# Attention phase: separate completion semaphores for the q and k bf16 parts staged through DRAM

A Trainium2 kernel in raw Bass, reviewed for correctness before it was run.

## The reference

~~~python
import numpy as np
import jax
import jax.numpy as jnp
def _softmax(x, axis=-1):
    return jax.nn.softmax(x, axis=axis)
def _gelu(x):
    return jax.nn.gelu(x, approximate=True)
def _silu(x):
    return jax.nn.silu(x)
def _sigmoid(x):
    return jax.nn.sigmoid(x)
def _layernorm(x, axis=-1, eps=1e-05):
    m = jnp.mean(x, axis=axis, keepdims=True)
    v = jnp.var(x, axis=axis, keepdims=True)
    return (x - m) / jnp.sqrt(v + eps)
def _scatter_add(tgt, idx, src, axis=0):
    return tgt.at[idx].add(src)
def _segment_sum(src, seg, n):
    return jax.ops.segment_sum(src, seg, n)
kernel_name = 'mk_recurrent_d2_jaxref_r8_782e93'
def setup_inputs(seed: int=0):
    np.random.seed(seed)
    _w = jnp.asarray
    def _L0_attn_setup():
        import jax, jax.numpy as jnp
        import numpy as np
        NUM_HEAD = 16
        SCALE = 8.0
        LN_EPS = 1e-05
        key = jax.random.key(seed)
        ks = jax.random.split(key, 9)
        B, S, D = (4, 256, 128)
        s = 1.0 / np.sqrt(D)
        return {'x': jax.random.normal(ks[0], (B, S, D), dtype=jnp.float32), 'Wq': jax.random.normal(ks[1], (D, D), dtype=jnp.float32) * s, 'bq': jax.random.normal(ks[2], (D,), dtype=jnp.float32) * 0.01, 'Wk': jax.random.normal(ks[3], (D, D), dtype=jnp.float32) * s, 'bk': jax.random.normal(ks[4], (D,), dtype=jnp.float32) * 0.01, 'Wv': jax.random.normal(ks[5], (D, D), dtype=jnp.float32) * s, 'bv': jax.random.normal(ks[6], (D,), dtype=jnp.float32) * 0.01, 'Wf': jax.random.normal(ks[7], (D, D), dtype=jnp.float32) * s, 'bf': jax.random.normal(ks[8], (D,), dtype=jnp.float32) * 0.01}
    _L0_attn_in = _L0_attn_setup()
    def _L0_ffn_setup():
        import jax, jax.numpy as jnp
        import numpy as np
        TOP_K = 8
        key = jax.random.key(seed)
        ks = jax.random.split(key, 6)
        B, S, D, F, E = (2, 128, 128, 64, 64)
        x = jax.random.normal(ks[0], (B, S, D), dtype=jnp.float32)
        centroids = jax.random.normal(ks[1], (E, D), dtype=jnp.float32) * 0.05
        expert_biases = jnp.zeros((E,), dtype=jnp.float32)
        Ws_up = jax.random.normal(ks[2], (D, F), dtype=jnp.float32) / np.sqrt(D)
        Ws_down = jax.random.normal(ks[3], (F, D), dtype=jnp.float32) / np.sqrt(F)
        W_up = jax.random.normal(ks[4], (E, D, F), dtype=jnp.float32) / np.sqrt(D)
        W_down = jax.random.normal(ks[5], (E, F, D), dtype=jnp.float32) / np.sqrt(F)
        return {'x': x, 'centroids': centroids, 'expert_biases': expert_biases, 'Ws_up': Ws_up, 'Ws_down': Ws_down, 'W_up': W_up, 'W_down': W_down}
    _L0_ffn_in = _L0_ffn_setup()
    def _L1_attn_setup():
        import jax, jax.numpy as jnp
        import numpy as np
        LN_EPS = 1e-05
        def _layer_norm(c, ln_w, ln_b):
            mu = jnp.mean(c, axis=-1, keepdims=True)
            var = jnp.mean(jnp.square(c - mu), axis=-1, keepdims=True)
            return (c - mu) * jax.lax.rsqrt(var + LN_EPS) * ln_w + ln_b
        key = jax.random.key(seed)
        k_x, k_w, k_b, k_g, k_beta = jax.random.split(key, 5)
        B, S, D, H = (8, 256, 128, 128)
        x = jax.random.normal(k_x, (B, S, D), dtype=jnp.float32)
        W = jax.random.normal(k_w, (4 * H, D), dtype=jnp.float32) * (1.0 / np.sqrt(D))
        b = jax.random.normal(k_b, (4 * H,), dtype=jnp.float32) * 0.01
        ln_w = jnp.ones((H,), dtype=jnp.float32) + 0.01 * jax.random.normal(k_g, (H,), dtype=jnp.float32)
        ln_b = 0.01 * jax.random.normal(k_beta, (H,), dtype=jnp.float32)
        return {'x': x, 'W': W, 'b': b, 'ln_w': ln_w, 'ln_b': ln_b}
    _L1_attn_in = _L1_attn_setup()
    def _L1_ffn_setup():
        import jax, jax.numpy as jnp
        import numpy as np
        NUM_EXPERTS = 8
        TOP_K = 2
        CAP_RATIO = 1.25
        INIT_STD = 0.02
        key = jax.random.key(seed)
        k1, k2, k3, k4 = jax.random.split(key, 4)
        B, T, H, F = (4, 256, 128, 512)
        x = jax.random.normal(k1, (B, T, H), jnp.float32)
        router_w = jax.random.normal(k2, (NUM_EXPERTS, H), jnp.float32) * INIT_STD
        w1 = jax.random.normal(k3, (NUM_EXPERTS, H, F), jnp.float32) * INIT_STD
        w2 = jax.random.normal(k4, (NUM_EXPERTS, F, H), jnp.float32) * INIT_STD
        return {'x': x, 'router_w': router_w, 'w1': w1, 'w2': w2}
    _L1_ffn_in = _L1_ffn_setup()
    _d = {'L0_attn_x': _L0_attn_in['x'], 'L0_attn_Wq': _L0_attn_in['Wq'], 'L0_attn_bq': _L0_attn_in['bq'], 'L0_attn_Wk': _L0_attn_in['Wk'], 'L0_attn_bk': _L0_attn_in['bk'], 'L0_attn_Wv': _L0_attn_in['Wv'], 'L0_attn_bv': _L0_attn_in['bv'], 'L0_attn_Wf': _L0_attn_in['Wf'], 'L0_attn_bf': _L0_attn_in['bf'], 'L0_ffn_centroids': _L0_ffn_in['centroids'], 'L0_ffn_expert_biases': _L0_ffn_in['expert_biases'], 'L0_ffn_Ws_up': _L0_ffn_in['Ws_up'], 'L0_ffn_Ws_down': _L0_ffn_in['Ws_down'], 'L0_ffn_W_up': _L0_ffn_in['W_up'], 'L0_ffn_W_down': _L0_ffn_in['W_down'], 'L1_attn_W': _L1_attn_in['W'], 'L1_attn_b': _L1_attn_in['b'], 'L1_attn_ln_w': _L1_attn_in['ln_w'], 'L1_attn_ln_b': _L1_attn_in['ln_b'], 'L1_ffn_router_w': _L1_ffn_in['router_w'], 'L1_ffn_w1': _L1_ffn_in['w1'], 'L1_ffn_w2': _L1_ffn_in['w2']}
    _x0 = _d['L0_attn_x']
    _d['L0_attn_x'] = jax.random.normal(jax.random.fold_in(jax.random.key(seed), 1), (8, 512, 128), dtype=_x0.dtype)
    del _x0
    return _d
def reference(L0_attn_x, L0_attn_Wq, L0_attn_bq, L0_attn_Wk, L0_attn_bk, L0_attn_Wv, L0_attn_bv, L0_attn_Wf, L0_attn_bf, L0_ffn_centroids, L0_ffn_expert_biases, L0_ffn_Ws_up, L0_ffn_Ws_down, L0_ffn_W_up, L0_ffn_W_down, L1_attn_W, L1_attn_b, L1_attn_ln_w, L1_attn_ln_b, L1_ffn_router_w, L1_ffn_w1, L1_ffn_w2):
    def _L0_attn_ref(x, Wq, bq, Wk, bk, Wv, bv, Wf, bf):
        import jax, jax.numpy as jnp
        import numpy as np
        NUM_HEAD = 16
        SCALE = 8.0
        LN_EPS = 1e-05
        B, S, D = x.shape
        d = D // NUM_HEAD
        q = x @ Wq + bq
        k = x @ Wk + bk
        v = x @ Wv + bv
        q = q.reshape(B * NUM_HEAD, -1, d)
        k = k.reshape(B * NUM_HEAD, -1, d)
        v = v.reshape(B * NUM_HEAD, -1, d)
        attn = jax.nn.softmax(jnp.einsum('bqd,bkd->bqk', q, k) * SCALE, axis=-1)
        ctx = jnp.einsum('bqk,bkd->bqd', attn, v).reshape(B, S, D)
        ctx = ctx + x
        mu = jnp.mean(ctx, axis=-1, keepdims=True)
        var = jnp.var(ctx, axis=-1, keepdims=True)
        ctx = (ctx - mu) * jax.lax.rsqrt(var + LN_EPS)
        return ctx @ Wf + bf
    def _L0_ffn_ref(x, centroids, expert_biases, Ws_up, Ws_down, W_up, W_down):
        import jax, jax.numpy as jnp
        import numpy as np
        TOP_K = 8
        B, S, D = x.shape
        E = centroids.shape[0]
        T = B * S
        xf = x.reshape(T, D)
        shared = jax.nn.silu(xf @ Ws_up) @ Ws_down
        aff = xf @ centroids.T
        biased = aff + expert_biases
        _, idx = jax.lax.top_k(biased, TOP_K)
        sel = jnp.take_along_axis(aff, idx, axis=1)
        w = jax.nn.sigmoid(sel)
        w = w / (jnp.sum(w, axis=-1, keepdims=True) + 1e-08)
        cw = jnp.zeros((T, E), dtype=x.dtype).at[jnp.arange(T)[:, None], idx].add(w)
        h = jax.nn.silu(jnp.einsum('td,edf->etf', xf, W_up))
        y = jnp.einsum('etf,efd->etd', h, W_down)
        routed = jnp.einsum('etd,te->td', y, cw)
        return (shared + routed).reshape(B, S, D)
    def _L1_attn_ref(x, W, b, ln_w, ln_b):
        import jax, jax.numpy as jnp
        import numpy as np
        LN_EPS = 1e-05
        def _layer_norm(c, ln_w, ln_b):
            mu = jnp.mean(c, axis=-1, keepdims=True)
            var = jnp.mean(jnp.square(c - mu), axis=-1, keepdims=True)
            return (c - mu) * jax.lax.rsqrt(var + LN_EPS) * ln_w + ln_b
        B, S, D = x.shape
        H = W.shape[0] // 4
        gates = jnp.einsum('bsd,gd->bsg', x, W) + b
        f, i, o, z_raw = jnp.split(gates, 4, axis=-1)
        f = jax.nn.sigmoid(f)
        i = jax.nn.sigmoid(i)
        o = jax.nn.sigmoid(o)
        z = jnp.tanh(z_raw)
        def step(c, fioz_t):
            f_t, i_t, o_t, z_t = fioz_t
            c = f_t * c + i_t * z_t
            h = o_t * jnp.tanh(_layer_norm(c, ln_w, ln_b))
            return (c, h)
        c0 = jnp.zeros((B, H), dtype=x.dtype)
        fs = jnp.swapaxes(f, 0, 1)
        is_ = jnp.swapaxes(i, 0, 1)
        os_ = jnp.swapaxes(o, 0, 1)
        zs = jnp.swapaxes(z, 0, 1)
        _, h_seq = jax.lax.scan(step, c0, (fs, is_, os_, zs))
        return jnp.swapaxes(h_seq, 0, 1)
    def _L1_ffn_ref(x, router_w, w1, w2):
        import jax, jax.numpy as jnp
        import numpy as np
        NUM_EXPERTS = 8
        TOP_K = 2
        CAP_RATIO = 1.25
        INIT_STD = 0.02
        B, T, H = x.shape
        E, K = (NUM_EXPERTS, TOP_K)
        xf = x.reshape(-1, H)
        N = xf.shape[0]
        P = N * K
        capacity = int(CAP_RATio * N * K / E) + 1 if False else int(CAP_RATIO * N * K / E) + 1
        logits = xf @ router_w.T
        probs = jax.nn.softmax(logits, axis=-1)
        k_probs, k_idx = jax.lax.top_k(probs, K)
        k_probs = k_probs / jnp.sum(k_probs, axis=-1, keepdims=True)
        flat_e = k_idx.reshape(-1)
        onehot = jax.nn.one_hot(flat_e, E, dtype=jnp.int32)
        rank = jnp.take_along_axis(jnp.cumsum(onehot, axis=0) - 1, flat_e[:, None], axis=1)[:, 0]
        keep = rank < capacity
        slot = jnp.minimum(rank, capacity - 1)
        token_id = jnp.arange(P) // K
        dispatched = jnp.where(keep[:, None], xf[token_id], 0.0)
        buf = jnp.zeros((E, capacity, H), x.dtype).at[flat_e, slot].add(dispatched)
        h = jax.nn.silu(jnp.einsum('ech,ehf->ecf', buf, w1))
        out_buf = jnp.einsum('ecf,efh->ech', h, w2)
        pair_out = out_buf[flat_e, slot] * keep[:, None].astype(x.dtype)
        combined = jnp.sum(pair_out.reshape(N, K, H) * k_probs[..., None], axis=1)
        return combined.reshape(B, T, H) + x
    x = L0_attn_x
    xn = _layernorm(x, axis=-1)
    s = _L0_attn_ref(xn, L0_attn_Wq, L0_attn_bq, L0_attn_Wk, L0_attn_bk, L0_attn_Wv, L0_attn_bv, L0_attn_Wf, L0_attn_bf)
    g = _silu(_L0_ffn_ref(xn, L0_ffn_centroids, L0_ffn_expert_biases, L0_ffn_Ws_up, L0_ffn_Ws_down, L0_ffn_W_up, L0_ffn_W_down))
    x = x + s * g
    xn = _layernorm(x, axis=-1)
    s = _L1_attn_ref(xn, L1_attn_W, L1_attn_b, L1_attn_ln_w, L1_attn_ln_b)
    g = _silu(_L1_ffn_ref(xn, L1_ffn_router_w, L1_ffn_w1, L1_ffn_w2))
    x = x + s * g
    return x
_drawn_inputs = setup_inputs
def setup_inputs(seed=0):
    import zlib
    import numpy as np
    out = dict(_drawn_inputs(seed))
    spreads = {'L0_ffn_expert_biases': (0.0, 0.1)}
    factors = {'L0_attn_bq': 5.465,
     'L0_attn_bk': 5.38,
     'L0_attn_bv': 8.0,
     'L0_attn_bf': 8.0,
     'L1_attn_b': 8.0,
     'L1_attn_ln_w': 200.0,
     'L1_attn_ln_b': 78.047,
     'L1_ffn_router_w': 8.0,
     'L1_ffn_w1': 7.916,
     'L1_ffn_w2': 7.879}
    for name, (base, spread) in spreads.items():
        noise = np.random.default_rng([zlib.crc32(name.encode()), seed]).standard_normal(out[name].shape)
        drawn = base * np.exp(spread * noise) if base else spread * noise
        out[name] = jnp.asarray(drawn.astype(out[name].dtype))
    for name, factor in factors.items():
        out[name] = (out[name] * factor).astype(out[name].dtype)
    return out
~~~

## The kernel before

This version failed with a semaphore race:

~~~text
SemaphoreRace: SP (I-165) waits for semaphore $119 a_parts_out >= 144, which can be met by SP (I-139) (incremented it to 112), SP (I-140) (incremented it to 128), SP (I-141) (incremented it to 144) and also by SP (I-144) (incremented it to 160), SP (I-145) (incremented it to 176), SP (I-146) (incremented it to 192): on hardware the wait may pass after either.
~~~

Parts that the change does not touch are left out, as marked.

~~~python
import numpy as np
import concourse.bass as bass
from concourse import mybir
from contextlib import ExitStack
ALU = mybir.AluOpType
ACT = mybir.ActivationFunctionType
AX = mybir.AxisListType
F32 = mybir.dt.float32
BF16 = mybir.dt.bfloat16
F16 = mybir.dt.float16
P = 128
D = 128
BATCH, SEQ = 8, 512
NTOK = BATCH * SEQ
TOK = 512
TILES = TOK // P
PASSES = BATCH // 2
CH, DH = 16, 8
GT = 32
NG = P // GT
KT = CH * GT // P
SCALE = 8.0
LN_EPS = 1e-5
E0, K0 = 64, 8
E1, K1 = 8, 2
CAPACITY = int(1.25 * NTOK * K1 / E1) + 1
UNITS = 32
WS = 64.0
TERMS = [(a, b) for a in range(3) for b in range(3)]
ROWS = DH * len(TERMS)
MROW = 96
KROWS = MROW + 2
# ... lines 33 to 58 left out
def attention_phase(nc, io, scratch, ident, identh, consts_ready, sel, sel_built):
    with ExitStack() as ctx:
        def sb(name, shape, dt=F32):
            return ctx.enter_context(nc.sbuf_tensor(name, shape, dt))
        def sem(name):
            return ctx.enter_context(nc.semaphore(name))
        wq, wk, wv, wf = (sb(f"a_w{n}", [P, D]) for n in "qkvf")
        bf = sb("a_bf", [P, 1])
        brow = [sb(f"a_b{n}row", [1, D]) for n in "qk"]
        onerow = sb("a_onerow", [1, P])
        bv = sb("a_bv", [P, KT, DH])
        cent = sb("a_cent", [P, E0])
        ebias = sb("a_ebias", [P, E0])
        xin = [sb(f"a_xin{p}", [P, TILES, D]) for p in range(2)]
        xn = [sb(f"a_xn{p}", [P, TILES, D]) for p in range(2)]
        stats = sb("a_stats", [P, TILES, 6])
        meanvar = sb("a_meanvar", [P, TILES, 2])
        rstd = sb("a_rstd", [P, TILES, 1])
        vareps = sb("a_vareps", [P, TILES, 1])
        cvareps = sb("a_cvareps", [P, 1])
        neghalf = sb("a_neghalf", [P, TILES])
        xnT = sb("a_xnT", [P, TOK])
        xh = sb("a_xh", [P, TOK], F16)
        xl = sb("a_xl", [P, TOK], F16)
        full = [sb(f"a_{n}32", [P, TOK]) for n in "qk"]
        rest = [sb(f"a_{n}rest", [P, TOK]) for n in "qk"]
        parts = [sb(f"a_{n}parts", [P, 3, TOK], BF16) for n in "qk"]
        stack = [[sb(f"a_{n}stack{p}", [KROWS, TILES, NG, CH * GT], BF16) for p in range(2)] for n in "qk"]
        vtmp = sb("a_vtmp", [P, TOK // GT, KT, DH])
        vst = [sb(f"a_vst{p}", [P, TOK // GT, KT, 32]) for p in range(2)]
        probs = sb("a_probs", [P, 2, NG, 512])
        mx = [sb(f"a_mx{p}", [P, NG, KT]) for p in range(2)]
        zeros = sb("a_zeros", [P, TOK])
        ones = sb("a_ones", [P, 2 * TOK], BF16)
        mneg = sb("a_mneg", [P, 2, NG * KT], BF16)
        mT = sb("a_mT", [P, GT], BF16)
        oT = sb("a_oT", [P, CH, 32])
        rden = sb("a_rden", [P, CH, 1])
        ctx_sb = sb("a_ctx", [P, D])
        res = sb("a_res", [P, D])
        xkeep = sb("a_xkeep", [P, TILES, D])
        cstats = sb("a_cstats", [P, 6])
        cmv = sb("a_cmv", [P, 2])
        crstd = sb("a_crstd", [P, 1])
        cn = sb("a_cn", [P, D])
        cT = sb("a_cT", [P, TOK])
        sT = sb("a_sT", [P, TOK])
        aff = sb("a_aff", [P, TILES, E0])
        biased = sb("a_biased", [P, TILES, E0])
        best = sb("a_best", [P, TILES, 8])
        dropped = sb("a_dropped", [P, TILES, E0])
        mask = sb("a_mask", [P, TILES, E0])
        esig = sb("a_esig", [P, TILES, E0])
        wsel = sb("a_wsel", [P, TILES, E0])
        wsum = sb("a_wsum", [P, TILES, 1])
        wsume = sb("a_wsume", [P, TILES, 1])
        wrec = sb("a_wrec", [P, TILES, 1])
        cw = sb("a_cw", [P, TILES, E0])
        cwhl = sb("a_cwhl", [P, TILES, 2, E0], F16)
        cwT = sb("a_cwT", [P, TOK], F16)
        score = ctx.enter_context(nc.psum_tensor("a_score", [P, 2, 512], F32))
        mxps = ctx.enter_context(nc.psum_tensor("a_mxps", [P, 2, 2, 512], F32))
        ops = ctx.enter_context(nc.psum_tensor("a_ops", [P, 512], F32))
        misc = ctx.enter_context(nc.psum_tensor("a_misc", [P, 512], F32))
        misch = misc[:].bitcast(F16)
        w_in = sem("a_w_in")
        x_in = [sem(f"a_x_in{p}") for p in range(2)]
        ln_eps, c_eps = sem("a_ln_eps"), sem("a_c_eps")
        ln_stats, ln_aggr, ln_rstd = sem("a_ln_stats"), sem("a_ln_aggr"), sem("a_ln_rstd")
        xn_ready = sem("a_xn_ready")
        misc_full, misc_free = sem("a_misc_full"), sem("a_misc_free")
        first_part, split, xsplit = sem("a_first_part"), sem("a_split"), sem("a_xsplit")
        x_out = sem("a_x_out")
        qk_in = [sem(f"a_qk_in{p}") for p in range(2)]
        parts_out = sem("a_parts_out")
        small = sem("a_small")
        init = [sem(f"a_init{p}") for p in range(2)]
        vinit = [sem(f"a_vinit{p}") for p in range(2)]
        v_ready = sem("a_v_ready")
        score_full, exp_done = sem("a_score_full"), sem("a_exp_done")
        mx_full, mx_done = sem("a_mx_full"), sem("a_mx_done")
        mneg_done, mT_done = sem("a_mneg_done"), sem("a_mT_done")
        m_in = sem("a_m_in")
        pv_done = sem("a_pv_done")
        o_out, den_done = sem("a_o_out"), sem("a_den_done")
        kept = sem("a_kept")
        ctx_done, res_done = sem("a_ctx_done"), sem("a_res_done")
        c_stats, c_aggr, c_rstd, cn_done = (sem(f"a_c_{n}") for n in ("stats", "aggr", "rstd", "norm"))
        s_out = sem("a_s_out")
        biased_done, best_done, drop_done = sem("a_biased"), sem("a_best_done"), sem("a_drop_done")
        esig_done, pool_r, dve_r = sem("a_esig_done"), sem("a_pool_router"), sem("a_dve_router")
        cw_out = sem("a_cw_out")
        W_LOADS = 4 + 3 + NG + 2
        STACK_LOADS = 2 * len(TERMS)
        EARLY = ("xnT", "q", "k")
        MID = ["V", "logits", "cn3p", "sTp", "xnT", "cn0", "q", "k", "cn1", "cwT", "cn2"]
        FIRST = [x for x in MID if x not in ("cn3p", "sTp")]
        SIXTH = [x for x in MID if x not in EARLY]
        START = [("xnT", 0), ("q", 0), ("k", 0), ("V", 0), ("logits", 0), ("xnT", 1), ("q", 1), ("k", 1), ("cwT", 0)]
        LAST = ["cn3p", "sTp", "cn0", "cn1", "cn2", "cn3", "sT"]
        OFFSET = len(START) + len(FIRST) - len(MID)
        def misc_use(s, name):
            if isinstance(s, str):
                return START.index((name, int(s[-1])))
            if s.first():
                return len(START) + FIRST.index(name)
            if s.last():
                return OFFSET + len(MID) * (BATCH - 2) + len(SIXTH) + LAST.index(name)
            return s.at(len(MID), OFFSET + (SIXTH if s.ending() else MID).index(name))
        SLOTS = {(0, 2): ["V"], (0, 3): ["logits"], (1, 0): ["cn3p"], (1, 1): ["sTp"], (1, 3): ["xnT"],
                 (2, 0): ["cn0"], (2, 1): ["q"], (2, 2): ["k"], (2, 3): ["cn1"], (3, 1): ["cwT"], (3, 3): ["cn2"]}
        def slot(s, tau, kt):
            names = SLOTS.get((tau, kt), [])
            skip = ("cn3p", "sTp") if s.first() else ()
            if s.ending():
                skip = EARLY + ("V", "logits", "cwT") if s.last() else EARLY
            return [x for x in names if x not in skip]
        def prepared(s, name):
            return s.after_next() if name in EARLY else s.next()
        def mx_pairs(s, tau, kt):
            ahead = tau + 1 if kt == 0 else tau + 2
            js = ((6, 7), (0, 1), (2, 3), (4, 5))[kt]
            if s.last() and ahead > TILES - 1:
                return []
            return [(ahead, j) for j in js]
        def period(f):
            def body(i):
                for p in range(2):
                    for tau in range(TILES):
                        f(Stage(i, p), tau)
            return body
        NONE, SECOND = Stage(0, 0), Stage(0, 1)
        PRE, PRE2 = "pre0", "pre1"
        block = ctx.enter_context(nc.Block())
        @block.sync
        def _(sp):
            x_t = io["x"].rearrange("(n p) d -> p n d", p=P)
            def load_x(s):
                apart(sp)
                sp.dma_start(xin[s.p][:], x_t[:, bass.ds(s.i * (2 * TILES) + s.p * TILES, TILES), :]
                             ).then_inc(x_in[s.p], 16)
            def constant_rows(p):
                sp.wait_ge(small, 4)
                reps = TILES * CH * GT * NG // (2 * TOK)
                for side in range(2):
                    sp.dma_start(stack[side][p][ROWS:MROW].rearrange("r n g x -> r (n g x)").rearrange(
                        "r (k x) -> r k x", k=reps), zeros[ROWS:MROW].bitcast(BF16).unsqueeze(1).broadcast_to(
                        [MROW - ROWS, reps, 2 * TOK])).then_inc(init[p], 16)
                sp.dma_start(stack[1][p][MROW:KROWS].rearrange("r n g x -> r (n g x)").rearrange(
                    "r (k x) -> r k x", k=reps), ones[MROW:KROWS].unsqueeze(1).broadcast_to(
                    [KROWS - MROW, reps, 2 * TOK])).then_inc(init[p], 16)
            def parts_to_dram(n, side):
                if not (isinstance(n.i, int) and n.i == 0):
                    sp.wait_ge(qk_in[n.p], n.own(16 * STACK_LOADS, 0))
                    apart(sp)
                sp.wait_ge(split, n.at(6, 3 * side + 3))
                apart(sp)
                for a in range(3):
                    sp.dma_start(scratch["parts"][n.p, side, a].rearrange("n p x -> p n x"),
                                 parts[side][:, a, :].rearrange("p (n x) -> p n x", n=TILES)
                                 ).then_inc(parts_out, 16)
            def stack_in(n, side, which=range(3)):
                sp.wait_ge(parts_out, n.at(96, 48 * side + 48))
                for a in which:
                    there = scratch["parts"][n.p, side, a].rearrange("n (g j k) x -> j (n g) (k x)", g=NG, j=DH)
                    for b in range(3):
                        r = DH * (3 * b + a if side else 3 * a + b)
                        sp.dma_start(stack[side][n.p][r:r + DH].rearrange("j n g x -> j (n g) x"), there
                                     ).then_inc(qk_in[n.p], 16)
            def x_parts_out(n):
                sp.wait_ge(xsplit, n.at(2, 2))
                apart(sp)
                sp.dma_start(scratch["xh0"][:, n.tokens()], xh[:]).then_inc(x_out, 16)
                sp.dma_start(scratch["xl0"][:, n.tokens()], xl[:]).then_inc(x_out, 16)
            def max_rows(s, tau):
                where, at = (s if tau < TILES else s.next()), tau % TILES
                sp.wait_ge(mT_done, s.at(TILES, tau + 1))
                apart(sp)
                for q in range(CH // KT):
                    sp.dma_start(stack[0][where.p][MROW:KROWS, at].rearrange(
                        "a g (k q t) -> a (g k) q t", k=KT, t=GT)[:, :, q, :], mT[GT * q:GT * q + GT]
                        ).then_inc(m_in, 16)
            def cw_store(s, n):
                sp.wait_ge(misc_free, misc_use(s, "cwT") + 1)
                apart(sp)
                sp.dma_start(scratch["cw0"][:, n.tokens()], cwT[:]).then_inc(cw_out, 16)
            def s_store(s, name, prev):
                sp.wait_ge(misc_free, misc_use(s, name) + 1)
                apart(sp)
                sp.dma_start(scratch["s0"][:, prev], sT[:]).then_inc(s_out, 16)
            load_x(Stage(0, 0))
            for dst, src in ((wq, "wq"), (wk, "wk"), (wv, "wv"), (wf, "wf"), (brow[0], "bq"), (brow[1], "bk"), (bf, "bf"),
                             (cent, "cent")):
                sp.dma_start(dst[:], io[src]).then_inc(w_in, 16)
            sp.dma_start(ebias[:], io["ebias"].broadcast_to([P, E0])).then_inc(w_in, 16)
            for cq in range(NG):
                sp.dma_start(bv[GT * cq:GT * cq + GT, :, :],
                             io["bv"].rearrange("o (k c j) -> o k c j", c=4, j=DH)[:, :, cq, :]
                             .broadcast_to([GT, KT, DH])).then_inc(w_in, 16)
            load_x(Stage(0, 1))
            constant_rows(0)
            parts_to_dram(NONE, 0)
            sp.wait_ge(init[0], 16 * 3)
            stack_in(NONE, 0, (0,))
            parts_to_dram(NONE, 1)
            stack_in(NONE, 0, (1, 2))
            stack_in(NONE, 1)
            constant_rows(1)
            x_parts_out(NONE)
            for side in range(2):
                parts_to_dram(SECOND, side)
            x_parts_out(SECOND)
            cw_store(PRE, NONE)
            max_rows(NONE, 0)
            def step(s, tau):
                n, m = s.next(), s.after_next()
                more, further = not s.last(), not s.ending()
                if tau == 0 and further:
                    sp.wait_ge(xn_ready, s.at(TILES, TILES))
                    load_x(m)
                if tau == 0 and more:
                    if not s.first():
                        sp.wait_ge(score_full, s.at(64, 0))
                    else:
                        sp.wait_ge(init[1], 16 * 3)
                    stack_in(n, 0)
                if more or tau < TILES - 1:
                    max_rows(s, tau + 1)
                if tau == 0 and more:
                    stack_in(n, 1)
                if tau == 3 and further:
                    for side in range(2):
                        parts_to_dram(m, side)
                    x_parts_out(m)
                if tau == 1 and not s.first():
                    prev = bass.ds(s.i * (2 * TOK) + (s.p - 1) * TOK, TOK)
                    s_store(s, "sTp", prev)
                if tau == 3 and more:
                    cw_store(s, n)
            passes(sp, period(step))
            s_store(Stage(PASSES - 1, 1), "sT", slice(NTOK - TOK, NTOK))
            sp.wait_ge(s_out, 16 * BATCH)
            sp.wait_ge(cw_out, 16 * BATCH)
            sp.wait_ge(x_out, 32 * BATCH)
        @block.gpsimd
        def _(pool):
            def inverse_std(n):
                pool.wait_ge(ln_eps, n.at(1, 1))
                pool.tensor_tensor(rstd[:], vareps[:], neghalf[:, 0:TILES].unsqueeze(2), ALU.pow
                                   ).then_inc(ln_rstd, 1)
            def split3(s, n, side):
                pool.wait_ge(first_part, n.at(2, side + 1))
                if not n.first():
                    pool.wait_ge(parts_out, n.at(96, 0))
                f, r, pt, base = full[side], rest[side], parts[side], 3 * side
                pool.tensor_tensor(r[:], f[:], pt[:, 0, :], ALU.subtract).then_inc(split, 1)
                pool.wait_ge(split, n.at(6, base + 1))
                pool.tensor_tensor(pt[:, 1, :], r[:], zeros[:], ALU.add).then_inc(split, 1)
                pool.wait_ge(split, n.at(6, base + 2))
                pool.tensor_tensor(pt[:, 2, :], r[:], pt[:, 1, :], ALU.subtract).then_inc(split, 1)
            def split_x(s, n):
                pool.wait_ge(misc_free, misc_use(s, "xnT") + 1)
                if not n.first():
                    pool.wait_ge(x_out, n.at(32, 0))
                pool.tensor_tensor(xh[:], xnT[:], zeros[:], ALU.add).then_inc(xsplit, 1)
                pool.wait_ge(xsplit, n.at(2, 1))
                pool.tensor_tensor(xl[:], xnT[:], xh[:], ALU.subtract).then_inc(xsplit, 1)
            def values(s, n):
                pool.wait_ge(misc_free, misc_use(s, "V") + 1)
                if isinstance(s, str):
                    pool.wait_ge(vinit[0], 2)
                elif not s.first():
                    pool.wait_ge(pv_done, s.at(16, 0))
                else:
                    pool.wait_ge(vinit[1], 2)
                pool.tensor_tensor(vst[n.p][:, :, :, 0:DH], vtmp[:],
                                   bv[:].unsqueeze(1).broadcast_to([P, TOK // GT, KT, DH]), ALU.add
                                   ).then_inc(v_ready, 1)
            def router_bias(s, n):
                pool.wait_ge(misc_free, misc_use(s, "logits") + 1)
                pool.tensor_tensor(biased[:], aff[:], ebias[:].unsqueeze(1).broadcast_to([P, TILES, E0]),
                                   ALU.add).then_inc(biased_done, 1)
            def router_weights(s, n):
                pool.wait_ge(dve_r, n.at(5, 5))
                pool.tensor_tensor(cw[:], wsel[:], wrec[:].broadcast_to([P, TILES, E0]), ALU.mult
                                   ).then_inc(pool_r, 1)
                pool.wait_ge(pool_r, n.at(3, 1))
                pool.tensor_tensor(cwhl[:, :, 0, :], cw[:], zeros[:, 0:TILES * E0].rearrange(
                    "p (t e) -> p t e", t=TILES), ALU.add).then_inc(pool_r, 1)
                pool.wait_ge(pool_r, n.at(3, 2))
                pool.tensor_tensor(cwhl[:, :, 1, :], cw[:], cwhl[:, :, 0, :], ALU.subtract).then_inc(pool_r, 1)
            def context(s, tau):
                pool.wait_ge(den_done, s.at(TILES, tau + 1))
                pool.tensor_tensor(ctx_sb[:].rearrange("p (c j) -> p c j", c=CH), oT[:, :, 0:DH],
                                   rden[:].broadcast_to([P, CH, DH]), ALU.mult).then_inc(ctx_done, 1)
                pool.wait_ge(ctx_done, s.at(TILES, tau + 1))
                pool.wait_ge(kept, s.at(1, 1))
                pool.tensor_tensor(res[:], ctx_sb[:], xkeep[:, tau, :], ALU.add).then_inc(res_done, 1)
            def context_norm(s, tau):
                pool.wait_ge(c_eps, s.at(TILES, tau + 1))
                pool.tensor_tensor(crstd[:], cvareps[:], neghalf[:, 0:1], ALU.pow).then_inc(c_rstd, 1)
                if not (s.first() and tau == 0):
                    pool.wait_ge(misc_full, misc_use(s, f"cn{tau - 1}" if tau else "cn3p") + 1)
                pool.wait_ge(c_rstd, s.at(TILES, tau + 1))
                apart(pool)
                pool.tensor_scalar(cn[:], res[:], cmv[:, 0:1], crstd[:], ALU.subtract, ALU.mult
                                   ).then_inc(cn_done, 1)
            pool.wait_ge(small, 4)
            inverse_std(NONE)
            inverse_std(SECOND)
            pool.wait_ge(w_in, 16 * W_LOADS)
            split3(PRE, NONE, 0)
            split3(PRE, NONE, 1)
            split_x(PRE, NONE)
            values(PRE, NONE)
            router_bias(PRE, NONE)
            split3(PRE2, SECOND, 0)
            split3(PRE2, SECOND, 1)
            split_x(PRE2, SECOND)
            router_weights(PRE, NONE)
            def back(s):
                return Stage(s.i, 0) if s.p else Stage(s.i - 1, 1)
            def keep(s):
                pool.wait_ge(xn_ready, s.at(TILES, TILES))
                if not s.first():
                    pool.wait_ge(res_done, s.at(TILES, 0))
                pool.tensor_tensor(xkeep[:].rearrange("p n d -> p (n d)"), xn[s.p][:].rearrange("p n d -> p (n d)"),
                                   zeros[:], ALU.add).then_inc(kept, 1)
            def step(s, tau):
                n, m, more, further = s.next(), s.after_next(), not s.last(), not s.ending()
                before = (s, tau - 1) if tau else (back(s), TILES - 1)
                if tau == 2 and further:
                    split_x(s, m)
                if not (s.first() and tau == 0):
                    context(*before)
                if tau == 0:
                    keep(s)
                if tau == 1 and further:
                    inverse_std(m)
                if not (s.first() and tau == 0):
                    context_norm(*before)
                if s.last():
                    for k in ((0,), (1,), (2,), (3, 4, 5))[tau]:
                        build_selectors(pool, sel, sel_built, k)
                if tau == 0 and more:
                    values(s, n)
                    router_bias(s, n)
                if tau == 2 and more:
                    router_weights(s, n)
                if tau == 2 and further:
                    split3(s, m, 0)
                    split3(s, m, 1)
            passes(pool, period(step))
            context(Stage(PASSES - 1, 1), TILES - 1)
            context_norm(Stage(PASSES - 1, 1), TILES - 1)
        @block.scalar
        def _(act):
            def take(s, name, n):
                if name in ("q", "k"):
                    side = "qk".index(name)
                    act.wait_ge(misc_free, misc_use(s, name) + 1)
                    if not n.first():
                        act.wait_ge(parts_out, n.at(96, 0))
                    act.activation(parts[side][:, 0, :], full[side][:], ACT.Copy).then_inc(first_part, 1)
                    return
                act.wait_ge(misc_full, misc_use(s, name) + 1)
                if name == "xnT":
                    if not n.first():
                        act.wait_ge(xsplit, n.at(2, 0))
                    op = act.activation(xnT[:], misc[:], ACT.Copy)
                elif name == "logits":
                    if not n.first():
                        act.wait_ge(biased_done, n.at(1, 0))
                        act.wait_ge(esig_done, n.at(1, 0))
                    op = act.activation(aff[:].rearrange("p t e -> p (t e)"), misc[:, :TILES * E0], ACT.Copy)
                elif name == "cwT":
                    if not n.first():
                        act.wait_ge(cw_out, n.at(16, 0))
                    op = act.activation(cwT[:], misch[:, :TOK], ACT.Copy)
                elif name[:2] == "cn":
                    t = int(name[2])
                    op = act.activation(cT[:, t * P:t * P + P], misc[:, :P], ACT.Copy)
                else:
                    if name == "sTp" and not (isinstance(s.i, int) and s.i == 0 and s.p == 1) or name == "sT":
                        done = s.at(16, -16) if name == "sTp" else s.at(16, 0)
                        act.wait_ge(s_out, done)
                    op = act.activation(sT[:], misc[:], ACT.Identity, bias=bf[:])
                op.then_inc(misc_free, 1)
                if name == "logits":
                    act.wait_ge(misc_free, misc_use(s, name) + 1)
                    if not n.first():
                        act.wait_ge(dve_r, n.at(5, 2 - 5))
                    act.activation(esig[:], aff[:], ACT.Tanh, scale=0.5).then_inc(esig_done, 1)
            take(PRE, "xnT", NONE)
            act.wait_ge(w_in, 16 * W_LOADS)
            for name, second in START[1:]:
                if name != "V":
                    take((PRE, PRE2)[second], name, (NONE, SECOND)[second])
            def step(s, tau):
                for kt in range(KT):
                    for g in range(NG):
                        act.wait_ge(score_full, s.at(64, 16 * tau + 4 * kt + g + 1))
                        if g == 0 and not (s.first() and 4 * tau + kt < 2):
                            act.wait_ge(pv_done, s.at(16, 4 * tau + kt - 1))
                        act.activation(probs[:, kt % 2, g, :], score[:, g % 2, :], ACT.Exp, scale=SCALE
                                       ).then_inc(exp_done, 1)
                    for name in slot(s, tau, kt):
                        if name != "V":
                            take(s, name, prepared(s, name))
            passes(act, period(step))
            last = Stage(PASSES - 1, 1)
            take(last, "cn3", last)
            take(last, "sT", last)
        @block.tensor
        def _(pe):
            def use(s, name):
                v = misc_use(s, name)
                if not (isinstance(v, int) and v == 0):
                    pe.wait_ge(misc_free, v)
            def fill(s, name, n):
                use(s, name)
                if name == "xnT":
                    pe.wait_ge(xn_ready, n.at(TILES, TILES))
                    for t in range(TILES):
                        op = pe.transpose(misc[:, t * P:t * P + P], xn[n.p][:, t, :], ident[:])
                elif name in ("q", "k"):
                    if name == "q":
                        pe.wait_ge(misc_free, misc_use(s, "xnT") + 1)
                    if not n.first():
                        pe.wait_ge(split, n.at(6, 0))
                    for t in range(TILES):
                        pe.matmul(misc[:, t * P:t * P + P], onerow[:], brow["qk".index(name)][:],
                                  start=True, stop=False)
                        op = pe.matmul(misc[:, t * P:t * P + P], xnT[:, t * P:t * P + P],
# ... lines 493 to 582 left out
        def _(dve):
# ... lines 584 to 600 left out
            def transpose_values(s, n):
# ... lines 602 to 604 left out
                dve.transpose(vtmp[:].rearrange("p g k j -> p (g k j)"), misc[:]).then_inc(misc_free, 1)
            def transpose_rows(s, n, side):
                dve.wait_ge(misc_full, misc_use(s, "qk"[side]) + 1)
                if not n.first():
                    dve.wait_ge(split, n.at(6, 0))
                dve.transpose(full[side][:], misc[:]).then_inc(misc_free, 1)
            def maximum(s, ahead, j):
                dve.wait_ge(mx_full, s.at(32, 8 * ahead + j + 1))
# ... lines 613 to 701 left out
            def step(s, tau):
# ... lines 703 to 705 left out
                for kt in range(KT):
# ... lines 707 to 727 left out
                    for name in slot(s, tau, kt):
                        if name in ("q", "k"):
                            transpose_rows(s, m, "qk".index(name))
                        if name == "V":
                            transpose_values(s, n)
# ... lines 733 to 739 left out
UPC = (1, 4)
NQ = (UNITS + 1, UNITS)
SHARED = D // 2
RING = (6, 8)
LAG = 4
CHUNK = 8
JOBS = 2 * UNITS // CHUNK
YS = WS * WS
USES = (["prodT", "xnT", "logits", "f", "i", "z", "o", "rank", "cT", "cwT", "nT"], ["prodT"])
DVE_USES = ["prodT", "rank", "cT"]
ACT_USES = [u for u in USES[0] if u not in DVE_USES]
NBANKS = 3
PE_AT = {"prodT": 6, "xnT": 13, "logits": 14, "f": 15, "i": 16, "z": 17, "o": 18, "cT": 23, "rank": 24,
         "nT": 30, "cwT": 31}
ACT_AT = {"g": 3, "xnT": 13, "logits": 14, "f": 15, "i": 16, "z": 17, "o": 18, "share": 19, "nT": 30,
          "cwT": 31}
DVE_AT = {"prod": 4, "xadd": 6, "stats": 7, "norm": 10, "top0": 15, "lin_f": 16, "lin_i": 17, "top1": 18,
          "lin_o": 19, "scan": 20, "share": 21, "count": 22, "cstats": 24, "caggr": 25, "cnorm": 27, "cut": 28}
USES = (sorted(USES[0], key=lambda u: (PE_AT[u], USES[0].index(u))), USES[1])
DVE_USES = [u for u in USES[0] if u in DVE_USES]
ACT_USES = [u for u in USES[0] if u in ACT_USES]
POOL_AT = {"rstd": 8, "split": 14, "iz": 18, "crstd": 25, "s1": 31}
PER = {"unit": NQ, "c": (UNITS // UPC[0], UNITS // UPC[1]), "once": (1, 1), "prep": (1, 0),
# ... lines 763 to 814 left out
def mixture_phase(nc, io, scratch, ident, identh, sel):
    with ExitStack() as ctx:
        def sb(name, shape, dt=F32):
            return ctx.enter_context(nc.sbuf_tensor("m_" + name, shape, dt))
        def sem(name):
            return ctx.enter_context(nc.semaphore("m_" + name))
# ... lines 821 to 861 left out
        hps = ctx.enter_context(nc.psum_tensor("m_h", [P, 2, 512], F32))
        cps = ctx.enter_context(nc.psum_tensor("m_c", [P, 2, 512], F32))
        yps = ctx.enter_context(nc.psum_tensor("m_y", [P, 512], F32))
        mps = ctx.enter_context(nc.psum_tensor("m_m", [P, NBANKS, 512], F32))
# ... lines 866 to 875 left out
        ln_stats, ln_aggr, ln_eps, ln_rstd = (sem("ln_" + n) for n in ("stats", "aggr", "eps", "rstd"))
        xn_ready, split, parts_out = sem("xn_ready"), sem("split"), sem("parts_out")
        gate_lin, iz_done, scan_done = sem("gate_lin"), sem("iz_done"), sem("scan_done")
        c_stats, c_aggr, c_eps, c_rstd = (sem("c_" + n) for n in ("stats", "aggr", "eps", "rstd"))
# ... lines 880 to 882 left out
        W_LOADS = 5
        TOPS = 6 + 5 + 1
        SHARES = 2 + 2 + 2
        COUNTS = 1 + TILES
# ... lines 887 to 889 left out
        JOB_AT = {(0, 0, 0, 2): 2, (0, 0, 0, 5): 3, (0, 0, 0, 9): 4, (0, 0, 0, 13): 5, (0, 0, 0, 17): 6,
# ... lines 891 to 901 left out
        def _(sp):
            def load(s):
                n = s.layer
                if n:
                    before = Turn(0, s.i, s.p)
                    sp.wait_ge(parts_out, before.n("parts", 32))
                    apart(sp)
                    sp.wait_ge(cw_out, before.n("dma", 16))
# ... lines 910 to 925 left out
            def load_chunk(j):
                layer, side, units, k = chunk(j)
                src = io[("up", "down")[side] + str(layer)]
                sp.dma_start(raw[k][:], src[:, units, :]).then_inc(raw_in[k], 16)
            load_chunk(0)
# ... lines 931 to 951 left out
            def follow(b, q):
# ... lines 953 to 968 left out
                if q == 16:
                    sp.wait_ge(split, b.n("two", 2))
                    apart(sp)
                    sp.dma_start(scratch["xh1"][:, b.tokens()], oh[:]).then_inc(parts_out, 16)
                    sp.dma_start(scratch["xl1"][:, b.tokens()], ol[:]).then_inc(parts_out, 16)
                if q == 31:
                    sp.wait_ge(act_rel, b.n("act_rel", ACT_USES.index("cwT") + 1))
# ... lines 976 to 984 left out
            sp.wait_ge(x_out, 2 * 16 * BATCH)
            sp.wait_ge(parts_out, 32 * BATCH)
            sp.wait_ge(cw_out, 16 * BATCH)
            sp.wait_ge(s_out, 16 * BATCH)
        @block.gpsimd
        def _(pool):
# ... lines 991 to 1005 left out
            def follow(b, q):
                if b.layer:
                    return
                for name in steps_at(POOL_AT, q):
# ... lines 1010 to 1012 left out
                    elif name == "split":
                        pool.wait_ge(act_rel, b.n("act_rel", ACT_USES.index("xnT") + 1))
                        if not b.first():
                            pool.wait_ge(parts_out, b.n("parts", 0))
                        pool.tensor_tensor(oh[:], xnT[:], zeros[:], ALU.add).then_inc(split, 1)
                        pool.wait_ge(split, b.n("two", 1))
# ... lines 1019 to 1221 left out
        def _(dve):
            def lift(j, side, layer, src, part):
                high, low = ((wuh, wul), (wdh, wdl))[side]
                dve.tensor_scalar(high[layer][part], src[:], WS, None, ALU.mult).then_inc(wsplit, 1)
                dve.wait_ge(wsplit, 2 * j + 1)
                dve.scalar_tensor_tensor(low[layer][part], src[:], WS, high[layer][part], ALU.mult, ALU.subtract
                                         ).then_inc(wsplit, 1)
            def do_job(j):
                if j == JOBS:
# ... lines 1231 to 1233 left out
                    return
                layer, side, units, k = chunk(j)
                order = (j - layer) // 2 + 1
                dve.wait_ge(raw_in[k], 16 * order)
                lift(j + layer, side, layer, raw[k], (slice(None), units, slice(None)))
            def unit(s, q):
                k, r, r0 = s.place(q), RING[s.layer], rows(q)
# ... lines 1241 to 1402 left out
def build_program(nc, io):
    def dram(name, shape, dt=F32):
        return nc.dram_tensor("t_" + name, shape, dt, kind="Internal").ap()
# ... lines 1406 to 1413 left out
    with ExitStack() as ctx:
        ident = ctx.enter_context(nc.sbuf_tensor("ident", [P, P], F32))
        identh = ctx.enter_context(nc.sbuf_tensor("identh", [P, P], F16))
        sel = [ctx.enter_context(nc.sbuf_tensor(f"sel{k}", [2 * (E0, E1)[k], UNITS // UPC[k], P], F16))
               for k in range(2)]
        sel_built = ctx.enter_context(nc.semaphore("sel_built"))
        consts_ready = ctx.enter_context(nc.semaphore("consts_ready"))
# ... lines 1421 to 1431 left out
def kernel(**inputs):
# ... lines 1433 to 1455 left out
    io = {k: nc.dram_tensor(k, v.shape, mybir.dt.from_np(v.dtype), kind="ExternalInput").ap()
          for k, v in arrays.items()}
    io["out"] = nc.dram_tensor("out", [NTOK, D], F32, kind="ExternalOutput").ap()
# ... lines 1459 to 1462 left out
~~~

## The change

The q and k projections are each split into three bf16 parts, stored to a DRAM scratch, and loaded back in stacked form for the score matmuls. One semaphore used to count the stores of both sides. Now `parts_out` is a pair, one for q and one for k, each rising by 48 per stage. Every waiter (the stack loads on SP, the split on GpSimd, the first-part copy on ScalarE) waits on its own side's count.

~~~diff
--- before.py
+++ after.py
@@ -129,9 +129,9 @@
         misc_full, misc_free = sem("a_misc_full"), sem("a_misc_free")
         first_part, split, xsplit = sem("a_first_part"), sem("a_split"), sem("a_xsplit")
         x_out = sem("a_x_out")
         qk_in = [sem(f"a_qk_in{p}") for p in range(2)]
-        parts_out = sem("a_parts_out")
+        parts_out = [sem(f"a_{x}parts_out") for x in "qk"]
         small = sem("a_small")
         init = [sem(f"a_init{p}") for p in range(2)]
         vinit = [sem(f"a_vinit{p}") for p in range(2)]
         v_ready = sem("a_v_ready")
@@ -215,11 +215,11 @@
                 apart(sp)
                 for a in range(3):
                     sp.dma_start(scratch["parts"][n.p, side, a].rearrange("n p x -> p n x"),
                                  parts[side][:, a, :].rearrange("p (n x) -> p n x", n=TILES)
-                                 ).then_inc(parts_out, 16)
+                                 ).then_inc(parts_out[side], 16)
             def stack_in(n, side, which=range(3)):
-                sp.wait_ge(parts_out, n.at(96, 48 * side + 48))
+                sp.wait_ge(parts_out[side], n.at(48, 48))
                 for a in which:
                     there = scratch["parts"][n.p, side, a].rearrange("n (g j k) x -> j (n g) (k x)", g=NG, j=DH)
                     for b in range(3):
                         r = DH * (3 * b + a if side else 3 * a + b)
@@ -308,9 +308,9 @@
                                    ).then_inc(ln_rstd, 1)
             def split3(s, n, side):
                 pool.wait_ge(first_part, n.at(2, side + 1))
                 if not n.first():
-                    pool.wait_ge(parts_out, n.at(96, 0))
+                    pool.wait_ge(parts_out[side], n.at(48, 0))
                 f, r, pt, base = full[side], rest[side], parts[side], 3 * side
                 pool.tensor_tensor(r[:], f[:], pt[:, 0, :], ALU.subtract).then_inc(split, 1)
                 pool.wait_ge(split, n.at(6, base + 1))
                 pool.tensor_tensor(pt[:, 1, :], r[:], zeros[:], ALU.add).then_inc(split, 1)
@@ -417,9 +417,9 @@
                 if name in ("q", "k"):
                     side = "qk".index(name)
                     act.wait_ge(misc_free, misc_use(s, name) + 1)
                     if not n.first():
-                        act.wait_ge(parts_out, n.at(96, 0))
+                        act.wait_ge(parts_out[side], n.at(48, 0))
                     act.activation(parts[side][:, 0, :], full[side][:], ACT.Copy).then_inc(first_part, 1)
                     return
                 act.wait_ge(misc_full, misc_use(s, name) + 1)
                 if name == "xnT":
~~~

## The check

The check is the build for the chip, then a run in the instruction-level simulator with its race detector on. The run must end, and the outputs must be finite and agree with the reference within bounds. The ways it can end:

A. it passes
B. a data race: two accesses to the same memory (SBUF, PSUM or DRAM) that nothing orders, a PSUM bank conflict among them
C. a semaphore race: a wait that different increments can meet, or an increment or clear that is not ordered with a wait and can change what the wait sees
D. deadlock or hang: instructions wait on each other for ever, whether the build finds the cycle, the simulator stops, or the run times out
E. NaN or inf turns up in an output or on the way
F. wrong values: finite, but they differ from the reference by more than the check allows
G. a read of memory that was never written or still holds another tile's data, or an access out of bounds
H. the build refuses the kernel: no space, an operand or instruction that the hardware rules do not allow, or a check of the builder such as low-precision accumulation
I. the chip stops the program with an error

## The review, before the run

**What the old fault was.** SP issues `parts_to_dram(SECOND, 0)` and `parts_to_dram(SECOND, 1)` with no wait on `parts_out` between them. Up to six stores are then in flight on one semaphore, and a wait for 144 could be met by k stores in place of q stores. The Trainium skill's DMA page says completion is not FIFO per issuing engine, so program order does not help.

**Counts on the new pair.**
- Each `parts_to_dram(n, side)` issues three stores of +16 on `parts_out[side]`, so stage number t leaves that semaphore at 48(t+1).
- `stack_in` waits for `n.at(48, 48)`: 48 for NONE, 96 for SECOND, 144 for the third stage. All three stores of that side are needed to reach each value.
- The next three stores on the same side are issued by SP after it has passed that wait. In the prologue, `stack_in(NONE, 0, (0,))` and `stack_in(NONE, 1)` precede the SECOND stores. In the loop, stage n's waits sit at tau 0 and the stores of m at tau 3. So at most one group of three is ever in flight per semaphore.
- The second `stack_in(NONE, 0, (1, 2))` waits for 48 again, which is already met and not ambiguous.

**Waits on other engines.**
- ScalarE: `act.wait_ge(parts_out[side], n.at(48, 0))` needs every earlier stage's stores of that side. Stage n's own stores cannot add to the count yet, because they need `split`, which needs `first_part` from the activation behind this wait.
- GpSimd: `pool.wait_ge(parts_out[side], n.at(48, 0))` in `split3` is closed the same way, since the stores wait for `split` at `n.at(6, 3 * side + 3)`.

**Ordering that the old combined count gave for free.**
- `parts[side]` is rewritten by ScalarE (part 0) and GpSimd (parts 1 and 2). Its only DMA reader is that side's store, so the per-side count covers it.
- `rest[side]` is last read by the third split op. SP waits for that op before it issues the store, so the store's completion covers this reuse too.
- `full[side]` is rewritten by DVE in `transpose_rows`, which waits for `split` at `n.at(6, 0)`. It never depended on `parts_out`.
- DRAM `scratch["parts"][n.p, side]` is overwritten only after `qk_in[n.p]` reaches `n.own(16 * STACK_LOADS, 0)`, all 18 loads of the previous stage of that parity. It is read back only after its own side's stores.
- `stack[side][n.p]` is refilled after `score_full` at `s.at(64, 0)`, or after `init[1]` on the first trip. This is unchanged.

**Similar semaphores.**
- `x_out`: `split_x` waits for the previous pair before it rewrites `xh`, so the pairs do not overlap.
- `cw_out` and `s_out` carry one store at a time, because the evacuations into `cwT` and `sT` wait for the previous store.
- `w_in` expects 4+3+4+2 = 13 loads; the code issues 8+1+4. `init[p]` expects three.
- `misc_free` is raised by two engines, but each use of the one bank follows the release of the last.

**Build and deadlock.** One semaphore is added. `parts_out` was $119, 31 more follow in this phase, and the core has 256, of which some are reserved. No remaining visible use treats the attention list as a single semaphore; the mixture phase has its own `parts_out`. Each new wait asks only for stores that the old one also required, so no new cycle arises.

**Least trust.** The old run stopped on the first loop trip, so nothing later has been shown clean. The PE waits on `qk_in` and `m_in` are not visible. A partial wait on `qk_in`, say q only, would have the same fault. Values, layouts and numerics are untouched by the change.

Chances: A 79%, B 4%, C 7%, D 3%, E 1%, F 4%, G 1%, H 1%, I 0%.

Forecast: A

## The result

The version passed the check. It also gave the right result on a Trainium2 chip.

## Why

**What the earlier run shows.** The race report names the wait that was unsafe. A wait for 144 on the shared `a_parts_out` is `n.at(96, 48 * side + 48)` for the second stage's q side, so it sits in `stack_in(n, 0)` with the second stage as n. The q stores I-139 to I-141 take the count to 144. The k stores I-144 to I-146 sit behind them on the same queue and take it to 192. SP issued both groups with no wait on `parts_out` between them, so k increments could stand in for missing q increments.

**The stack loads.** Each side now has its own semaphore and gains 3 × 16 = 48 per stage. `sp.wait_ge(parts_out[side], n.at(48, 48))` asks for 48 at NONE and 96 at SECOND. Before SECOND's stores SP has already waited for 48 on each side. So the step to 96 can come only from SECOND's own three stores on that side, and all three are needed.

**The loop.** Stage m's stores are issued at `tau == 3`, and in the next stage the same data is awaited at `tau == 0` as n. The following stores on that side come at `tau == 3` of that stage, after the wait. One group of three per semaphore is therefore the most that can be in flight.

**Rewriting the parts.** ScalarE's copy and GpSimd's split wait for `n.at(48, 0)`, which means all earlier stores of the same side. A store of stage n cannot add to the count early. It waits for `split`, whose first operation waits for `first_part`, and that comes from the activation behind the ScalarE wait.

**What the old count also covered.** The q copy used to wait for k stores as well, and no longer does. Nothing in the code shown needs that. `parts[side]` has one DMA reader, its own store. `full[side]` is guarded by `split`. The DRAM scratch is guarded by `qk_in[n.p]` before it is overwritten.

**Slips that would have broken it (not run).**
- With the stride left at 96 in `stack_in`, its call for the second stage's q side would wait for 144 on a semaphore that reaches 96. The next q stores stand later in SP's own code than that wait, so SP would never reach them: a hang.
- With `parts_out[0]` in the k branch of ScalarE, the overwrite of `parts[1]` would lose the wait that names the k store. Whether another chain would still order the two is not settled.
- With the stores of m moved ahead of the `tau == 0` wait for n, SP's own wait would no longer keep two groups of one side apart. The chain through `split`, behind the waits for `n.at(48, 0)`, would still do so, but SP would sit on its waits for stage m before it loaded stage n's stacks.

**What decides.** The version with the split semaphores passed with the race detector on, and the diff touches nothing else. The result does not say which other waits were close to trouble. The reasons for which the PE's use of `qk_in` and the reuse of `mT` hold lie partly in lines left out, so the runs vouch for them, not the code shown.

## On a chip

A simulator run has one timing of DMA completions, though its race detector also reports waits that another order could meet. The Trainium skill's DMA page says that a copy's engines finish independently and that completion is not FIFO per issuing engine. Here a Trainium2 run also gave the right result. That the waits hold under any completion order rests on the counting in the code and on the race detector's clean run, since one chip run need not meet every order.

## The review in hindsight

The forecast was right. The step that decided it was the in-flight count: "So at most one group of three is ever in flight per semaphore." It turns the per-side wait from a plausible repair into one that only the intended stores can meet, and it was traced through both the prologue and the loop.

The second useful step was to ask what the combined count had protected by accident, and to close `parts`, `rest`, `full` and the DRAM scratch one by one.

The review kept doubt on `qk_in` and `m_in`, whose waits on the PE side are left out. The pass settled that doubt. One support was thin: the budget argument reads `$119` as a running count of semaphores in use, which nothing shown confirms. The change adds only one semaphore, and the pass shows that it fits.

## What to carry to other kernels

When two groups of DMAs can be in flight together and a waiter needs only one of them, give each group its own semaphore; order on one queue does not separate their increments. After such a split, recompute every threshold with the new stride at every waiter, the engines that overwrite the source buffer included. Then check that the next group on the same semaphore is issued only after the wait for the previous one, and that no buffer relied on the wider wait.
